# A change to a kernel

A Trainium2 kernel in raw Bass. Each change is traced through the code before it is run; then its result is given, and at the end why.

## The inputs

The reference program's inputs, by name, type and shape:

~~~text
x: float32 [1250, 512]
src: int32 [40000]
dst: int32 [40000]
edge_weight: float32 [40000]
L0_gnn_W_self: float32 [512, 512]
L0_gnn_W_neigh: float32 [512, 512]
L0_gnn_bias: float32 [512]
L0_gnn_gamma: float32 [512]
L0_gnn_beta: float32 [512]
L0_mix_Wq: float32 [512, 512]
L0_mix_bq: float32 [512]
L0_mix_Wk: float32 [512, 512]
L0_mix_bk: float32 [512]
L0_mix_Wv: float32 [512, 512]
L0_mix_bv: float32 [512]
L0_mix_Wo: float32 [512, 512]
L0_mix_bo: float32 [512]
L0_mix_W1: float32 [512, 256]
L0_mix_b1: float32 [256]
L0_mix_W2: float32 [256, 512]
L0_mix_b2: float32 [512]
L0_mix_g1: float32 [512]
L0_mix_be1: float32 [512]
L0_mix_g2: float32 [512]
L0_mix_be2: float32 [512]
L0_ffn_Wg: float32 [512, 16]
L0_ffn_bg: float32 [16]
L0_ffn_We: float32 [16, 512, 512]
L0_ffn_be: float32 [16, 512]
L1_gnn_W_conv: float32 [512, 128]
L1_gnn_b_conv: float32 [128]
L1_gnn_W_lin: float32 [128, 512]
L1_gnn_b_lin: float32 [512]
L1_mix_Wq: float32 [512, 512]
L1_mix_bq: float32 [512]
L1_mix_Wk: float32 [512, 512]
L1_mix_bk: float32 [512]
L1_mix_Wv: float32 [512, 512]
L1_mix_bv: float32 [512]
L1_mix_Wo: float32 [512, 512]
L1_mix_bo: float32 [512]
L1_mix_temperature: float32 [1]
L1_ffn_ln_g: float32 [512]
L1_ffn_ln_b: float32 [512]
L1_ffn_w_r: float32 [8, 512]
L1_ffn_b_r: float32 [8]
L1_ffn_W1: float32 [8, 512, 2048]
L1_ffn_b1: float32 [8, 2048]
L1_ffn_W2: float32 [8, 2048, 512]
L1_ffn_b2: float32 [8, 512]
~~~

## The kernel

This version passes the check below. Parts that the changes do not touch are left out, as marked.

~~~python
import math
from contextlib import ExitStack, contextmanager
import concourse.bass as bass
from concourse import mybir
ALU = mybir.AluOpType
ACT = mybir.ActivationFunctionType
F32 = mybir.dt.float32
F32R = mybir.dt.float32r
I32 = mybir.dt.int32
U32 = mybir.dt.uint32
BF16 = mybir.dt.bfloat16
AX_X = mybir.AxisListType.X
P = 128
D = 512
KD = D // P
NODES = 1250
NT = 125
T = NODES // NT
HEADS, DH = 8, 64
# ... lines 20 to 26 stand in the diff
NG = (EDGES + NB * (GROUP - 1)) // GROUP
NG += NG % 2
CHUNKS = GROUP // P
SLOTS_PER_P = NG * CHUNKS
ONE_HOT = T * BUCKET
# ... lines 32 to 45 stand in the diff
GCN = 128
SLOT_TILES = (2 * NODES + EXPERTS * (P - 1)) // P
class Steps:
    def __init__(self, engine, semaphore):
        self.engine, self.semaphore = engine, semaphore
        self.before, self.done, self.round, self.per_round = 0, 0, None, 0
# ... lines 52 to 55 left out
    def step(self, instruction):
        instruction.then_inc(self.semaphore, 1)
        self.done += 1
    def settle(self):
        self.engine.wait_ge(self.semaphore, self.count())
    def link(self, instruction):
        self.step(instruction)
        self.settle()
    @contextmanager
    def rounds(self, n, per_round):
        self.before, self.done = self.before + self.done, 0
        with self.engine.Fori(0, n) as j:
            self.round, self.per_round = j, per_round
            yield j
            assert self.done == per_round, (self.done, per_round)
        self.before, self.done, self.round = self.before + n * per_round, 0, None
def staggered(steps, per_round, first, second, third, n=T, ways=2):
# ... lines 73 to 78 left out
    rounds = (n - 3) // ways
# ... lines 80 to 91 left out
def in_turn(first, third, n, ways):
    for t in range(n + 2):
        if t < n:
            first(t, t % ways)
        if t >= 2:
            third(t - 2, (t - 2) % ways)
# ... lines 98 to 101 left out
def tile(a, t):
    return a[0:NT, t, :] if isinstance(t, int) else a[0:NT, bass.ds(t, 1), :].squeeze(1)
def column(a, t):
    return a[0:NT, t:t + 1] if isinstance(t, int) else a[0:NT, bass.ds(t, 1)]
ROW_CUTS = (slice(0, 112), slice(112, NT))
# ... lines 107 to 112 left out
class Memory:
    def __init__(self, nc, stack, prefix=""):
        self.nc, self.stack, self.prefix, self.numbers = nc, stack, prefix, []
        if prefix:
            stack.callback(self.clear)
    def sb(self, name, shape, dtype=F32):
        return self.stack.enter_context(self.nc.sbuf_tensor(self.prefix + name, shape, dtype))
    def psum(self, name, shape, dtype=F32):
        return self.stack.enter_context(self.nc.psum_tensor(self.prefix + name, shape, dtype))
    def sem(self, name):
        semaphore = self.stack.enter_context(self.nc.semaphore(self.prefix + name))
        self.numbers.append(semaphore.num)
        return semaphore
    def clear(self):
        first = self.numbers[0]
        for i, number in enumerate(self.numbers):
            if i + 1 == len(self.numbers) or self.numbers[i + 1] != number + 1:
                self.nc.gpsimd.sem_clear(range(first, number + 1))
                first = self.numbers[min(i + 1, len(self.numbers) - 1)]
class Norm:
    def __init__(self, m, name):
        self.stats = m.sb(name + "_stats", [P, T, 6])
        self.mean, self.diff, self.var, self.std, self.rstd = (
            m.sb(f"{name}_{n}", [P, T]) for n in ("mean", "diff", "var", "std", "rstd"))
        self.var_ready = m.sem(name + "_var_ready")
        self.std_ready = m.sem(name + "_std_ready")
    def tile_stats(self, t):
        return self.stats[0:NT, t, :] if isinstance(t, int) else self.stats[0:NT, bass.ds(t, 1), :].squeeze(1)
    def all_stats(self, nc, steps, x):
        with steps.rounds(T // 2, 2) as j:
            for u in range(2):
                t = j * 2 + u
                steps.step(nc.vector.bn_stats(tile(self.stats, t), tile(x, t)))
        steps.settle()
    def variance(self, nc, steps, t=None):
        v = nc.vector
        mean, diff, var, std, rstd = (a[0:NT, :] if t is None else column(a, t)
                                      for a in (self.mean, self.diff, self.var, self.std, self.rstd))
        stats = self.stats[0:NT] if t is None else self.tile_stats(t)
# ... lines 152 to 164 left out
        steps.link(v.tensor_tensor(rstd, rstd, std, ALU.mult))
    def root(self, nc, act, t=None):
        act.wait_ge(self.var_ready, 1 if t is None else t + 1)
        std, var = (a[0:NT, :] if t is None else column(a, t) for a in (self.std, self.var))
        nc.scalar.activation(std, var, ACT.Sqrt).then_inc(self.std_ready, 1)
# ... lines 170 to 210 stand in the diff
                                  (self.weight, "edge_weight", s["loaded"])):
            sp.dma_start(to[:, 0:FULL], A[name][0:FULL * P].rearrange("(p e) -> p e", e=FULL)).then_inc(arrived, 16)
# ... lines 213 to 246 stand in the diff
                    self.records[0:rows, e, :], None).then_inc(g.scattered, 16)
        pool.wait_ge(g.scattered, 16 * (FULL + 1))
    def mark(self, nc, dve, c):
        s, v, r = self.s, nc.vector, slice(0, P)
        v.memset(self.dst_i[:, FULL:EP], DST).then_inc(s["padded"], 1)
        v.memset(self.src_i[:, FULL:EP], 0).then_inc(s["padded"], 1)
        v.memset(self.weight[:, FULL:EP], 0.0).then_inc(s["padded"], 1)
        dve.wait_ge(s["dst_loaded"], 32)
# ... lines 255 to 343 stand in the diff
        self.x, self.xn = None, m.sb("xn_rows", [P, T, D])
        self.ones, self.ident = m.sb("ones", [P, P]), m.sb("ident", [P, P])
        self.before, self.iota = m.sb("before", [P, P]), m.sb("iota", [P, ONE_HOT])
        self.slots, self.gates = m.sb("slots", [P, 2, T], U32), m.sb("gates", [P, 2, T])
        self.from_slots, self.in_last = m.sb("from_slots", [P, 2, T], U32), m.sb("in_last", [P, T])
        self.dinv = m.sb("dinv", [P, T])
        self.group_offset = m.sb("group_offset", [1, NG], I32)
        self.x_loaded = m.sem("x_loaded")
# ... lines 352 to 358 stand in the diff
        self.slot_rows = nc.dram_tensor("slot_rows", (self.slot_tiles * P, D), F32).ap()
        self.slot_out = nc.dram_tensor("slot_out", ((SLOT_TILES + 1) * P, D), F32).ap()
def load_matrix(sp, buffer, matrix, arrived):
# ... lines 362 to 379 stand in the diff
        beta = m.sb("beta", [P, D])
        cut = Cut(arena)
        qkv = cut.take(3, T, D)
        q, k, v_ = (qkv[:, i] for i in range(3))
        work, work2, wo, w1, w2, mixed_w = (cut.take(*shape) for shape in (
            (2, D), (2, D), (KD, D), (KD, 2 * P), (2, D), (KD, D)))
        kv_t, k_sum, q_sum, b2 = cut.take(KD, P), cut.take(D), cut.take(D), cut.take(D)
# ... lines 387 to 391 left out
        after = Cut(arena[:, 2 * T * DST + T * D:])
# ... lines 393 to 395 left out
        turned = m.sb("turned", [P, 2, KD, NT])
        hidden = m.sb("hidden", [P, 2, 2, NT])
        sink, source = m.sb("sink", [P, T, HEADS]), m.sb("source", [P, T, HEADS])
        to_sink, to_source = m.sb("to_sink", [P, T, HEADS]), m.sb("to_source", [P, T, HEADS])
        share, e_sum = m.sb("share", [P, T, HEADS]), m.sb("e_sum", [P, HEADS])
        n1, n2, n3 = Norm(m, "n1"), Norm(m, "n2"), Norm(m, "n3")
        banks = m.psum("banks", [P, 8, D])
# ... lines 403 to 410 stand in the diff
                 "cleared act_cleared d_in d_turned d_ready d_done d_out f_in f_turned f_ready h_done h_ready f_done f_out chain")
        s = {n: m.sem(n) for n in names.split()}
        block = stack.enter_context(nc.Block(no_gpsimd_drain=True))
        side_out = w["Wv"]
        late_turned, late_bank = k[:, 0:2, 0:KD * NT], banks[:, 7, 0:KD * NT]
        late_outputs = (ps_k, ps_q)
        def out(ps, t_rows=NT):
            return ps[0:NT, :]
        @block.sync
        def _(sp):
# ... lines 421 to 429 left out
            sp.dma_start(b1[:], A["L0_mix_b1"].rearrange("(k p) -> p k", p=P), allow_slow_non_contiguous=True).then_inc(s["weights"], 16)
            sp.wait_ge(s["weights"], 16 * 17)
            sp.wait_ge(g.x_loaded, 32)
            sp.wait_ge(s["v_done"], T + 2)
            sp.wait_ge(s["q_out"], T + 1)
# ... lines 435 to 441 stand in the diff
                         positions.zeros[:].unsqueeze(1).broadcast_to([P, SLOT_TILES + 1, D])).then_inc(positions.s["zeroed"], 16)
            for t in range(T):
                for i, to in enumerate((g.neighbour, g.own)):
                    sp.wait_ge(s["side_copied"], 2 * t + i + 1)
                    for cut in ROW_CUTS:
                        sp.dma_start(to[tile_rows(cut, t)], side_out[cut, 2 * (t % 2) + i, :]).then_inc(s[f"side_stored{t % 2}"], 16)
# ... lines 448 to 451 left out
        def _(pool):
# ... lines 453 to 460 left out
            nc.gpsimd.memset(b2, 0.0).then_inc(s["cleared"], 1)
            pool.wait_ge(s["cleared"], 1 + T + 1)
        @block.vector
        def _(dve):
            v = nc.vector
# ... lines 466 to 484 stand in the diff
                c.link(n2.apply(nc, work[r, u, :], tile(g.xn, t), t))
                c.link(v.tensor_tensor(work[r, u, :], work[r, u, :], rows["g1"][r, :], ALU.mult))
                v.tensor_tensor(work[r, u, :], work[r, u, :], rows["be1"][r, :], ALU.add).then_inc(s["in_ready"], 1)
            def add_bias(name, ps, to, t):
                dve.wait_ge(s[name + "_done"], t + (3 if name == "v" else 1))
                v.tensor_tensor(tile(to, t), out(ps), rows["b" + name][r, :], ALU.add).then_inc(s[name + "_out"], 1)
# ... lines 491 to 597 left out
            for t in range(T):
                if t + 3 < T:
                    prepare_ff(t + 3, (t + 1) % 2)
                if t == T - 1:
                    dve.wait_ge(s["f_turned"], T + 2)
                    c.settle()
                    c.step(v.memset(arena[:, 3 * T * D:3 * T * D + 3 * D], 0.0))
                add_up(t, t % 2)
            c.settle()
            c.link(v.memset(work2[:, 1, :], 0.0))
# ... lines 608 to 614 stand in the diff
                act.wait_ge(used, t + 1)
                nc.scalar.copy(turned[:, u].rearrange("p k n -> p (k n)"), ps_t[:, u, 0:KD * NT]).then_inc(ready, 1)
            def evacuate(t, u):
                copy_turned(s["turned_out"], s["turned_ready"], s["v_done"], t, u)
# ... lines 619 to 697 left out
        def _(pe):
            for n in ("turned_out", "v_done", "scaled_used", "w_used", "d_turned", "d_done", "f_turned", "h_done", "f_done"):
                pe.sem_inc(s[n], 2)
            pe.sem_inc(s["q_out"], 1)
            pe.sem_inc(s["k_out"], 1)
            pe.sem_inc(s["v_out"], 1)
# ... lines 704 to 709 left out
            ones = g.ones[0:NT, :]
# ... lines 711 to 795 left out
            def late_side(t, part):
# ... lines 797 to 804 left out
                weight, ps = w[("Wq", "Wk")[part]], late_outputs[part]
# ... lines 806 to 838 left out
            for t in range(T):
# ... lines 840 to 843 left out
                    ff_down(t - 1, (t - 1) % 2)
                for part in SIDE_IN_FF.get(t, ()):
                    late_side(*part)
            ff_down(T - 1, (T - 1) % 2)
# ... lines 848 to 854 stand in the diff
        edges = m.sb("edges", [P, SLOTS_PER_P, 4])
        to = m.sb("to", [P, BUFS, CHUNKS, ONE_HOT], F32R)
        row, row_high, row_low = (m.sb(n, [P, BUFS, CHUNKS, P], F32R) for n in ("row", "row_high", "row_low"))
        ps = m.psum("ps", [P, BUFS, 2, 512])
# ... lines 859 to 876 stand in the diff
            sp.dma_start(edges[:, 0:cut], sorted_edges[:, 0:cut]).then_inc(first_loaded, 16)
            sp.dma_start(edges[:, cut:], sorted_edges[:, cut:]).then_inc(loaded, 16)
            sp.wait_ge(loaded, 16)
            for cut in ROW_CUTS:
                sp.dma_start(g.xn[cut], g.neighbour.rearrange("(t p) d -> p t d", p=NT)[cut]).then_inc(arrived, 16)
# ... lines 882 to 884 left out
            sp.dma_start(x.gate_b[:], A["L0_ffn_bg"].rearrange("(e a) -> e a", a=1)).then_inc(arrived, 16)
            sp.wait_ge(arrived, 80)
        @block.gpsimd
        def _(pool):
            pool.wait_ge(first_loaded, 16)
            def build_rows(t, u):
# ... lines 891 to 904 stand in the diff
            dve.wait_ge(first_loaded, 16)
            def build_columns(t, u):
                if t == FIRST:
                    dve.wait_ge(loaded, 16)
# ... lines 909 to 915 stand in the diff
                at = dve.value_load(g.group_offset[0:1, t:t + 1] if isinstance(t, int)
                                    else g.group_offset[0:1, bass.ds(t, 1)], min_val=0, max_val=DST - BUCKET)
                dve.wait_ge(used, t + (BUFS + 1))
                dve.wait_ge(added, t + BUFS)
                part = totals[:, :, :, bass.ds(at, BUCKET)]
                v.tensor_tensor(part, part, ps[:, u, :, 0:ONE_HOT].rearrange("p m (b n) -> p m b n", b=T), ALU.add).then_inc(added, 1)
# ... lines 922 to 929 left out
        def _(act):
            act.wait_ge(first_loaded, 16)
            def scale(t, u):
                if is_tile(t, FIRST):
                    act.wait_ge(loaded, 16)
# ... lines 935 to 943 stand in the diff
        def _(pe):
            pe.sem_inc(used, BUFS)
            pe.sem_inc(added, BUFS)
            def product(t, u):
                pe.wait_ge(columns_made, t + 1)
                pe.wait_ge(added, t + 1)
                pe.wait_ge(rows_made, t + 1)
# ... lines 951 to 957 stand in the diff
                                     stop=(c == CHUNKS - 1))
                last.then_inc(used, 1)
            staggered(Steps(pe, chain), 0, nothing, product, nothing, NG, BUFS)
FT = DFF // P
FC = DFF // D
HALF = KD * DFF
class Experts:
    def __init__(self, nc, A, stack, arena):
        m = Memory(nc, stack, "ex_")
        self.up, self.down = A["L1_ffn_W1"], A["L1_ffn_W2"]
        self.weights = arena
        self.b1, self.turned = m.sb("b1", [P, EXPERTS * FT]), m.sb("turned", [P, KD, P])
        self.ends, self.low_end = m.sb("ends", [P, EXPERTS], I32), m.sb("low_end", [P, 1], I32)
        self.gate_b = m.sb("gate_b", [EXPERTS_0, 1])
        self.ln_g, self.ln_b = m.sb("ln_g", [P, KD]), m.sb("ln_b", [P, KD])
        self.expert_of, self.buffer_of = m.sb("expert_of", [P, SLOT_TILES], I32), m.sb("buffer_of", [P, SLOT_TILES], I32)
        self.loaded = {(u, part): m.sem(f"loaded{u}_{part}") for u in range(2) for part in ("up", "down")}
    def load(self, sp, e, u):
        up, down = (w[e] if isinstance(e, int) else w[bass.ds(e, 1)].squeeze(0) for w in (self.up, self.down))
        at = 2 * u * HALF
# ... lines 978 to 990 left out
class Scalars:
    def __init__(self, m, name):
        self.stats, self.both = m.sb(name + "_stats", [P, 2, 6]), m.sb(name + "_both", [P, T, 2])
        self.value, self.y, self.off = (m.sb(f"{name}_{n}", [P, 2]) for n in ("value", "y", "off"))
        self.half_i = m.sb(name + "_half_i", [P, 2], I32)
        self.roots, self.lift = m.sb(name + "_roots", [P, T, 2]), m.sb(name + "_lift", [P, T])
    def mean(self, t):
        return self.both[0:NT, t, 0:1]
    def rstd(self, t):
# ... lines 1000 to 1014 left out
    def take(self, v, c, x, t):
        self.moments(v, c, x, t)
        self.one_root(v, c, t)
# ... lines 1018 to 1022 left out
    def lifted(self, v, t):
# ... lines 1024 to 1041 left out
        last = nc.scalar.activation(out[:, k, :], turned[:, k, :], ACT.Identity, bias=x.ln_b[:, k:k + 1], scale=x.ln_g[:, k:k + 1])
    return last
def nodes(nc, A, g, x, arena, weights, counts, h):
    with ExitStack() as stack:
        m = Memory(nc, stack, "no_")
        def at(first, *shape):
            size = math.prod(shape)
            part = arena[:, first:first + size]
# ... lines 1050 to 1064 left out
        past = sums[:, 800:800 + SLOT_TILES * EXPERTS].rearrange("p (s e) -> p s e", e=EXPERTS)
# ... lines 1066 to 1069 left out
        normed, turned = m.sb("normed", [P, 2, D]), m.sb("turned", [P, 2, KD * NT])
        qw, kw, both = m.sb("qw", [P, 2, D]), m.sb("kw", [P, 2, D]), m.sb("both", [P, D])
        scaled, turned_row, b1_rows, conv_spread = kw, qw, both[:, 0:P], both[:, P:2 * P]
# ... lines 1073 to 1082 left out
        qk, q_sum, k_sum, sink, alloc, comp, scale, tmp = small
# ... lines 1084 to 1088 left out
        in_tiles, ends, first_slot = (m.sb(n, [P, EXPERTS]) for n in ("in_tiles", "ends", "first_slot"))
        spare, last_tile = sums[:, 1200:1200 + 2 * T].rearrange("p (n t) -> p n t", n=2), total
        in_tiles_i, tile_expert = m.sb("in_tiles_i", [P, EXPERTS], I32), m.sb("tile_expert", [P, SLOT_TILES])
        n1 = Scalars(m, "n1")
        whole, shift = m.sb("whole", [P, T]), m.sb("shift", [P, T])
        banks = m.psum("banks", [P, 8, D])
# ... lines 1095 to 1102 left out
        block = stack.enter_context(nc.Block(no_gpsimd_drain=True))
# ... lines 1104 to 1108 left out
        def _(sp):
# ... lines 1110 to 1141 left out
        def _(pool):
# ... lines 1143 to 1163 left out
        def _(act):
# ... lines 1165 to 1169 left out
            def ec_normal(t):
# ... lines 1171 to 1173 left out
                nc.scalar.activation(normed[r, t % 2, :], tile(g.x, t), ACT.Identity, bias=column(n1.lift, t),
                                     scale=n1.rstd(t)).then_inc(s["ec_normed"], 1)
# ... lines 1176 to 1208 left out
            def lift(t):
                act.wait_ge(s["h_ready"], t + 1)
                nc.scalar.activation(tile(g.xn, t), tile(g.x, t), ACT.Identity, bias=column(shift, t),
                                     scale=n1.second(t)).then_inc(s["rows_made"], 1)
# ... lines 1213 to 1229 left out
            c = Steps(dve, s["chain"])
# ... lines 1231 to 1585 left out
                turn_tile(("row", t), tile(g.xn, t))
# ... lines 1587 to 1606 left out
        turned, hidden_t = x.turned, m.sb("hidden_t", [P, FT, P])
# ... lines 1608 to 1615 left out
        block = stack.enter_context(nc.Block(no_gpsimd_drain=True))
# ... lines 1617 to 1796 left out
        arena = Memory(nc, stack).sb("arena", [P, 2 * 2 * HALF])
        weights, counts = (arena[:, i * T * DST:(i + 1) * T * DST].rearrange("p (t n) -> p t n", t=T) for i in range(2))
# ... lines 1799 to 1807 left out
def kernel(**inputs):
# ... lines 1809 to 1814 left out
    for name, a in inputs.items():
# ... lines 1816 to 1820 left out
        A[name] = nc.dram_tensor(name, a.shape, _mybir.dt.from_np(a.dtype), kind="ExternalInput").ap()
    A["out"] = nc.dram_tensor("out", (NODES, D), F32, kind="ExternalOutput").ap()
# ... lines 1823 to 1825 left out
~~~

## The check

Each version is built for the chip and then run in the instruction-level simulator with its race detector on. The run must end, and the outputs must be finite and agree with the reference within bounds. A version can fail by a data race, a semaphore race, a deadlock, NaN or inf, wrong values, a read of memory that it has not written, or a refusal by the build. The simulator fills memory that was never written with NaN and refuses most reads of bytes that still belong to an earlier tile.

## Change 1, to the kernel above

~~~diff
--- before.py
+++ after.py
@@ -20,7 +20,8 @@
 LN_EPS = 1e-5
 FLOW_EPS = 1e-6
 EDGES = 40000
-EP = EDGES // NT
+BANK = 12
+EP = -(-EDGES // (P * BANK)) * BANK
 BUCKET = 32
 NB = -(-NODES // BUCKET)
 GROUP = 512
@@ -32,14 +33,19 @@
 FULL = EDGES // P
 REST = EDGES - FULL * P
 DST = NB * BUCKET
-SECTION = 40
-SECTIONS = EP // SECTION
 BANKS = 4
+SECTION = BANKS * BANK
 SIDE = (3, 6)
 SIDE_IN_ATTEND = {0: ((6, "turn"),), 1: ((6, 0),), 3: ((6, 1), (7, "turn")), 5: ((7, 0),), 7: ((7, 1), (8, "turn"))}
 SIDE_BEHIND_ATTEND = ((8, 0), (8, 1), (9, "turn"))
 SIDE_IN_FF = {2: ((9, 0),), 4: ((9, 1),)}
-BANK = SECTION // BANKS
+BLOCKS = EP // BANK
+QUARTERS = 4
+QUARTER = NB // QUARTERS
+CELL = QUARTER * BANK
+UNITS = [(0, 0, 1), (0, 1, BANKS)] + [(n, 0, min(BANKS, BLOCKS - n * BANKS)) for n in range(1, -(-BLOCKS // BANKS))]
+MADE = 17
+TIMES, SHIFT = 8389, 20
 EXPERTS_0 = 16
 EXPERTS = 8
 DFF = 2048
@@ -170,41 +176,57 @@
     def apply(self, nc, out, x, t):
         return nc.vector.tensor_scalar(out, x, column(self.mean, t), column(self.rstd, t),
                                        ALU.subtract, ALU.mult)
+class Cut:
+    def __init__(self, arena):
+        self.arena, self.used = arena, 0
+    def take(self, *shape):
+        size = math.prod(shape)
+        part = self.arena[:, self.used:self.used + size]
+        self.used += size
+        if len(shape) == 1:
+            return part
+        if len(shape) == 2:
+            return part.rearrange("p (a b) -> p a b", a=shape[0])
+        return part.rearrange("p (a b c) -> p a b c", a=shape[0], b=shape[1])
 class Positions:
-    def __init__(self, nc, m, qkv, work, work2, turned, mixed_w, k_sum, q_sum, kv_t, banks):
-        flat = qkv[:].rearrange("p a t d -> p (a t d)")
-        half = NB * EP // 2
-        self.hot = flat[:, 0:half].bitcast(BF16).rearrange("p (b e) -> p b e", b=NB)
-        self.base_row = flat[0:2, half:2 * half].bitcast(BF16).rearrange("p (b e) -> p b e", b=NB)
-        self.chosen = flat[:, 2 * half:2 * half + NB * SECTION].rearrange("p (j b e) -> p j b e", j=BANKS, b=NB)
+    def __init__(self, nc, m, qkv, work, work2, turned, mixed_w, banks):
+        cut = Cut(qkv[:].rearrange("p a t d -> p (a t d)"))
+        self.hot = cut.take(NB * EP // 2).bitcast(BF16).rearrange("p (k n) -> p k n", k=BLOCKS)
+        self.chosen = cut.take(BANKS, NB * BANK)
+        self.same, self.from_own, self.from_bucket = (cut.take(CELL)[0:CELL] for _ in range(3))
+        self.resume, self.upto, self.minus, self.prefix, self.over = (
+            cut.take(QUARTERS, BLOCKS)[0:CELL] for _ in range(5))
+        self.prefix_i = cut.take(QUARTERS, BLOCKS)[0:CELL].bitcast(I32)
+        self.base_h = cut.take(QUARTERS * BLOCKS)[0:CELL].bitcast(BF16).rearrange("p (h q k) -> p h q k", h=2, q=QUARTERS)
+        self.ident_h = cut.take(P // 2).bitcast(BF16)
+        self.past = cut.take(QUARTERS, NG)[0:CELL]
+        self.first_rows, self.first_row = cut.take(QUARTER)[0:CELL], cut.take(1)[0:CELL]
+        self.groups, self.own_groups, self.groups_upto, self.last = (cut.take(QUARTERS)[0:CELL] for _ in range(4))
+        self.groups_i = cut.take(QUARTERS)[0:CELL].bitcast(I32)
+        self.table = cut.take(NG)[0:1]
+        assert cut.used <= 3 * T * D
         pieces = []
         for buffer in (work[:].rearrange("p u d -> p (u d)"), work2[:].rearrange("p u d -> p (u d)"),
                        turned[:].rearrange("p u k n -> p (u k n)")):
             pieces += [buffer[:, i * EP:(i + 1) * EP] for i in range(3)]
         self.src_i, self.dst_i, self.bucket_i, self.low_i = (p.bitcast(I32) for p in pieces[:4])
         self.weight, self.low, self.block, self.src_f, self.rank = pieces[4:9]
+        self.block_i = self.block.bitcast(I32)
         self.fill = mixed_w[:].rearrange("p k d -> p (k d)")[:, 0:SLOTS_PER_P * 4].rearrange("p (s f) -> p s f", f=4)
         self.high_r = m.sb("high_r", [P, EP], F32R)
         self.bucket = m.sb("bucket", [P, EP], BF16)
         self.before, self.ones = m.sb("before_h", [P, P], BF16), m.sb("ones_h", [P, P], BF16)
         self.zeros = m.sb("zeros", [P, D])
         self.records, self.edge_slot = m.sb("records", [P, EP, 4]), m.sb("edge_slot", [P, EP], U32)
-        self.ones_e, self.ends, self.base = self.rank[0:NB], k_sum[0:NB, 0:EP], q_sum[0:NB, 0:EP]
-        self.base_i = kv_t[0:NB].rearrange("p k n -> p (k n)")[:, 0:EP].bitcast(I32)
-        self.base_h = m.sb("base_h", [NB, 2, EP], BF16)
-        self.groups, self.groups_i, self.first, self.last = (
-            m.sb("groups", [NB, 1]), m.sb("groups_i", [NB, 1], I32), m.sb("first", [NB, 1]), m.sb("last", [NB, 1]))
-        self.past, self.table = k_sum[0:NB, EP:EP + NG], q_sum[0:1, EP:EP + NG]
         self.slot_i = m.sb("slot_i", [P, 2, SECTION], I32)
         self.ps = banks.rearrange("p (u j) n -> p u j n", u=2)
-        self.ps_total = banks[0:NB, 0, 0:EP]
-        self.ps_first, self.ps_table = banks[0:NB, 1, 0:1], banks[0:1, 2, 0:NG]
-        names = ("padded dst_loaded loaded made filled zeroed hot_made totalled grouped offset past_made tabled base_made base_stored "
-                 "base_loaded placed taken slots_made chain")
+        self.ps_count, self.ps_prefix = (banks[0:CELL, bank, 0:QUARTERS * BLOCKS].rearrange("p (q k) -> p q k", q=QUARTERS)
+                                         for bank in (4, 6))
+        self.ps_total, self.ps_first = banks[0:CELL, 5, 0:QUARTERS], banks[0:CELL, 7, 0:QUARTERS]
+        self.ps_table = banks[0:1, 0, 0:NG]
+        names = ("padded dst_loaded loaded made filled zeroed hot_made counted cumulated negated totalled prefixed grouped offset "
+                 "past_made tabled base_made placed taken slots_made chain")
         self.s = {n: m.sem("po_" + n) for n in names.split()}
-    def section(self, a, n, j):
-        at = n * SECTION + j * BANK
-        return a[:, :, at:at + BANK]
     def load(self, sp, A, g):
         s = self.s
         for to, name, arrived in ((self.dst_i, "dst", s["dst_loaded"]), (self.src_i, "src", s["loaded"]),
@@ -213,34 +235,52 @@
             if name == "dst":
                 sp.wait_ge(s["padded"], 3)
             sp.dma_start(to[0:REST, FULL:FULL + 1], A[name][FULL * P:EDGES].rearrange("(p e) -> p e", e=1)).then_inc(arrived, 16)
+        sp.wait_ge(s["made"], 1)
+        sp.dma_start(g.sorted_edges.rearrange("(p s) f -> p s f", p=P), self.fill).then_inc(s["filled"], 16)
         for cut in ROW_CUTS:
             sp.dma_start(g.x[cut], A["x"].rearrange("(t p) d -> p t d", p=NT)[cut]).then_inc(g.x_loaded, 16)
-        sp.wait_ge(s["made"], 1)
-        sp.dma_start(g.sorted_edges.rearrange("(p s) f -> p s f", p=P), self.fill).then_inc(s["filled"], 16)
     def constants(self, nc, pool, g):
         s = self.s
         nc.gpsimd.memset(self.fill, -1.0).then_inc(s["made"], 1)
         nc.gpsimd.memset(self.ones[:], 1.0).then_inc(s["made"], 1)
         nc.gpsimd.memset(g.ones[:], 1.0).then_inc(s["made"], 1)
-        pool.wait_ge(s["made"], 3)
+        nc.gpsimd.memset(g.ident[:], 0.0).then_inc(s["made"], 1)
+        nc.gpsimd.memset(self.zeros[:], 0.0).then_inc(s["made"], 1)
+        nc.gpsimd.memset(self.resume, 1.0).then_inc(s["made"], 1)
+        pool.wait_ge(s["made"], 6)
         nc.gpsimd.affine_select(out=self.before[:], in_=self.ones[:], compare_op=ALU.is_gt, fill=0.0, base=0,
                                 pattern=[[1, P]], channel_multiplier=-1).then_inc(s["made"], 1)
+        cells = g.ones[0:CELL, 0:CELL].rearrange("p (b e) -> p b e", b=QUARTER)
+        same, from_own = (a.rearrange("p (b e) -> p b e", b=QUARTER) for a in (self.same, self.from_own))
+        nc.gpsimd.affine_select(out=same, in_=cells, compare_op=ALU.is_ge, fill=0.0, base=0,
+                                pattern=[[-BANK, QUARTER], [0, BANK]], channel_multiplier=1).then_inc(s["made"], 1)
+        nc.gpsimd.affine_select(out=g.ident[:], in_=g.ident[:], compare_op=ALU.not_equal, fill=1.0, base=0,
+                                pattern=[[-1, P]], channel_multiplier=1).then_inc(s["made"], 1)
+        nc.gpsimd.affine_select(out=self.first_rows, in_=self.zeros[0:CELL, 0:QUARTER], compare_op=ALU.not_equal, fill=1.0,
+                                base=0, pattern=[[-BANK, QUARTER]], channel_multiplier=1).then_inc(s["made"], 1)
+        nc.gpsimd.affine_select(out=self.from_bucket.rearrange("p (b e) -> p b e", b=QUARTER),
+                                in_=self.zeros[0:CELL, 0:CELL].rearrange("p (b e) -> p b e", b=QUARTER),
+                                compare_op=ALU.is_gt, fill=-1.0, base=0,
+                                pattern=[[BANK, QUARTER], [0, BANK]], channel_multiplier=-1).then_inc(s["made"], 1)
+        nc.gpsimd.memset(self.resume[:, :, 0:1], 0.0).then_inc(s["made"], 1)
+        pool.wait_ge(s["made"], 12)
+        nc.gpsimd.affine_select(out=same, in_=same, compare_op=ALU.is_ge, fill=0.0, base=BANK - 1,
+                                pattern=[[BANK, QUARTER], [0, BANK]], channel_multiplier=-1).then_inc(s["made"], 1)
+        nc.gpsimd.tensor_copy(self.ident_h, g.ident[:]).then_inc(s["made"], 1)
         nc.gpsimd.affine_select(out=g.before[:], in_=g.ones[:], compare_op=ALU.is_gt, fill=0.0, base=0,
                                 pattern=[[1, P]], channel_multiplier=-1).then_inc(s["made"], 1)
         nc.gpsimd.iota(g.iota[:], pattern=[[1, ONE_HOT]], base=0, channel_multiplier=0,
                        allow_small_or_imprecise_dtypes=True).then_inc(s["made"], 1)
-        nc.gpsimd.memset(g.ident[:], 0.0).then_inc(s["made"], 1)
-        pool.wait_ge(s["made"], 7)
-        nc.gpsimd.affine_select(out=g.ident[:], in_=g.ident[:], compare_op=ALU.not_equal, fill=1.0, base=0,
-                                pattern=[[-1, P]], channel_multiplier=1).then_inc(s["made"], 1)
-        nc.gpsimd.memset(self.zeros[:], 0.0).then_inc(s["made"], 1)
-        pool.wait_ge(s["made"], 9)
+        pool.wait_ge(s["made"], 13)
+        nc.gpsimd.affine_select(out=from_own, in_=same, compare_op=ALU.is_ge, fill=0.0, base=0,
+                                pattern=[[-BANK, QUARTER], [-1, BANK]], channel_multiplier=1).then_inc(s["made"], 1)
+        pool.wait_ge(s["made"], MADE)
     def scatter(self, nc, pool, g):
         s = self.s
         pool.wait_ge(s["filled"], 16)
-        for n in range(SECTIONS):
-            pool.wait_ge(s["slots_made"], n + 1)
-            for e in range(n * SECTION, min((n + 1) * SECTION, FULL + 1)):
+        for i, (n, first, last) in enumerate(UNITS):
+            pool.wait_ge(s["slots_made"], i + 1)
+            for e in range(n * SECTION + first * BANK, min(n * SECTION + last * BANK, FULL + 1)):
                 rows = P if e < FULL else REST
                 nc.gpsimd.indirect_dma_start(
                     g.sorted_edges, bass.IndirectOffsetOnAxis(ap=self.edge_slot[0:rows, e:e + 1], axis=0),
@@ -255,89 +295,123 @@
         c.link(v.tensor_scalar(self.bucket_i[r], self.dst_i[r], 5, None, ALU.logical_shift_right))
         c.link(v.tensor_copy(self.bucket[r], self.bucket_i[r]))
         for b in range(NB):
-            last = v.tensor_scalar(self.hot[r, b, :], self.bucket[r], float(b), None, ALU.is_equal)
-        last.then_inc(s["hot_made"], 1)
-    def record(self, nc, dve, c, g):
+            last = v.tensor_scalar(self.hot[r, :, b * BANK:(b + 1) * BANK], self.bucket[r].rearrange("p (k e) -> p k e", k=BLOCKS),
+                                   float(b), None, ALU.is_equal)
+            if b % QUARTER == QUARTER - 1:
+                last.then_inc(s["hot_made"], 1)
+    def record_weights(self, nc, dve, c):
         s, v, r = self.s, nc.vector, slice(0, P)
-        records, block, src_f = self.records, self.block, self.src_f
-        c.step(v.memset(block, 0.0))
-        c.step(v.memset(self.ones_e, 1.0))
-        c.step(v.tensor_scalar(self.low_i[r], self.dst_i[r], BUCKET - 1, None, ALU.bitwise_and))
         dve.wait_ge(s["loaded"], 64)
         c.step(v.tensor_copy(self.high_r[r], self.weight[r]))
-        c.link(v.tensor_copy(src_f[r], self.src_i[r]))
-        c.step(v.tensor_copy(self.low[r], self.low_i[r]))
-        c.step(v.tensor_copy(records[r, :, 2], self.high_r[r]))
-        c.step(v.tensor_tensor(records[r, :, 3], self.weight[r], self.high_r[r], ALU.subtract))
-        for n in range(1, T):
-            c.link(v.scalar_tensor_tensor(block[r], src_f[r], float(NT * n), block[r], ALU.is_ge, ALU.add))
-        c.step(v.scalar_tensor_tensor(records[r, :, 0], block[r], -float(NT), src_f[r], ALU.mult, ALU.add))
-        c.link(v.scalar_tensor_tensor(records[r, :, 1], block[r], float(BUCKET), self.low[r], ALU.mult, ALU.add))
+        c.step(v.tensor_copy(self.src_f[r], self.src_i[r]))
+        c.step(v.tensor_scalar(self.low_i[r], self.dst_i[r], BUCKET - 1, None, ALU.bitwise_and))
+        c.step(v.tensor_scalar(self.block_i[r], self.src_i[r], TIMES, None, ALU.mult))
+        c.settle()
+        c.step(v.tensor_copy(self.records[r, :, 2], self.high_r[r]))
+        c.step(v.tensor_tensor(self.records[r, :, 3], self.weight[r], self.high_r[r], ALU.subtract))
+    def record_places(self, nc, dve, c):
+        v, r, records = nc.vector, slice(0, P), self.records
+        c.step(v.tensor_scalar(self.block_i[r], self.block_i[r], SHIFT, None, ALU.logical_shift_right))
+        c.link(v.tensor_copy(self.low[r], self.low_i[r]))
+        c.link(v.tensor_copy(self.block[r], self.block_i[r]))
+        c.step(v.scalar_tensor_tensor(records[r, :, 0], self.block[r], -float(NT), self.src_f[r], ALU.mult, ALU.add))
+        c.link(v.scalar_tensor_tensor(records[r, :, 1], self.block[r], float(BUCKET), self.low[r], ALU.mult, ALU.add))
     def bases(self, nc, dve, c, g):
         s, v = self.s, nc.vector
+        dve.wait_ge(s["made"], MADE)
+        c.link(v.reduce_sum(self.first_row, self.first_rows, AX_X))
+        dve.wait_ge(s["counted"], 1)
+        flat = [a.rearrange("p q k -> p (q k)") for a in (self.upto, self.resume, self.ps_count, self.minus)]
+        v.tensor_tensor_scan(flat[0], flat[1], flat[2], 0.0, ALU.mult, ALU.add).then_inc(s["cumulated"], 1)
+        v.tensor_scalar(flat[3], flat[2], -1.0, None, ALU.mult).then_inc(s["negated"], 1)
         dve.wait_ge(s["totalled"], 1)
-        c.link(v.tensor_tensor_scan(self.ends, self.ones_e, self.ps_total, 0.0, ALU.mult, ALU.add))
-        c.link(v.tensor_scalar(self.groups[:], self.ends[:, EP - 1:EP], float(GROUP - 1), None, ALU.add))
-        c.link(v.tensor_copy(self.groups_i[:], self.groups[:]))
-        c.link(v.tensor_scalar(self.groups_i[:], self.groups_i[:], 9, None, ALU.logical_shift_right))
-        v.tensor_copy(self.groups[:], self.groups_i[:]).then_inc(s["grouped"], 1)
+        c.link(v.tensor_scalar(self.groups, self.ps_total, float(GROUP - 1), None, ALU.add))
+        c.link(v.tensor_copy(self.groups_i, self.groups))
+        c.link(v.tensor_scalar(self.groups_i, self.groups_i, 9, None, ALU.logical_shift_right))
+        c.link(v.tensor_copy(self.groups, self.groups_i))
+        v.tensor_scalar(self.own_groups, self.groups, self.first_row[:, 0:1], None, ALU.mult).then_inc(s["grouped"], 1)
+        dve.wait_ge(s["grouped"], 1)
+        v.tensor_tensor_scan(self.groups_upto, g.ones[0:CELL, 0:QUARTERS], self.own_groups, 0.0, ALU.mult,
+                             ALU.add).then_inc(s["grouped"], 1)
+        dve.wait_ge(s["prefixed"], 1)
+        c.link(v.tensor_copy(self.prefix_i, self.ps_prefix))
+        c.link(v.tensor_scalar(self.prefix_i, self.prefix_i, 255, None, ALU.bitwise_and))
+        c.link(v.tensor_copy(self.base_h[:, 1], self.prefix_i))
+        c.link(v.tensor_tensor(self.over, self.ps_prefix, self.base_h[:, 1], ALU.subtract))
         dve.wait_ge(s["offset"], 1)
-        c.step(v.tensor_tensor(self.last[:], self.ps_first, self.groups[:], ALU.add))
-        c.link(v.tensor_scalar(self.first[:], self.ps_first, float(GROUP), None, ALU.mult))
-        c.link(v.scalar_tensor_tensor(self.base, self.ends, self.first[:, 0:1], self.ps_total, ALU.add, ALU.subtract))
-        c.link(v.tensor_copy(self.base_i, self.base))
-        c.link(v.tensor_scalar(self.base_i, self.base_i, 255, None, ALU.bitwise_and))
-        c.link(v.tensor_copy(self.base_h[:, 1, :], self.base_i))
-        v.tensor_tensor(self.base_h[:, 0, :], self.base, self.base_h[:, 1, :], ALU.subtract).then_inc(s["base_made"], 1)
-        v.tensor_scalar(self.past, g.iota[0:NB, 0:NG], self.last[:, 0:1], None, ALU.is_ge).then_inc(s["past_made"], 1)
+        first = self.ps_first.unsqueeze(2).broadcast_to([CELL, QUARTERS, BLOCKS])
+        v.scalar_tensor_tensor(self.base_h[:, 0], first, float(GROUP), self.over, ALU.mult, ALU.add).then_inc(s["base_made"], 1)
+        c.link(v.tensor_tensor(self.last, self.ps_first, self.groups, ALU.add))
+    def count_groups(self, nc, dve, g):
+        v, s = nc.vector, self.s
+        for q in range(QUARTERS):
+            v.tensor_scalar(self.past[:, q, :], g.iota[0:CELL, 0:NG], self.last[:, q:q + 1], None,
+                            ALU.is_ge).then_inc(s["past_made"], 1)
+    def take_table(self, nc, dve, c, g):
+        v, s = nc.vector, self.s
         dve.wait_ge(s["tabled"], 1)
         c.link(v.tensor_scalar(self.table, self.ps_table, float(NB - 1), float(BUCKET), ALU.min, ALU.mult))
-        v.tensor_copy(g.group_offset[0:1, :], self.table).then_inc(s["taken"], 2)
-    def move_bases(self, act, cell):
-        s = self.s
-        act.wait_ge(s["base_made"], 1)
-        act.dma_start(cell.rearrange("h (b e) -> b h e", b=NB), self.base_h[:]).then_inc(s["base_stored"], 16)
-        act.wait_ge(s["base_stored"], 16)
-        act.dma_start(self.base_row.rearrange("h b e -> h (b e)"), cell).then_inc(s["base_loaded"], 16)
-    def ranks(self, nc, dve, c, g):
+        c.link(v.tensor_copy(g.group_offset[0:1, :], self.table))
+    def ranks(self, nc, dve, c, units):
         s, v, r = self.s, nc.vector, slice(0, P)
-        for n in range(SECTIONS):
-            at = slice(n * SECTION, (n + 1) * SECTION)
-            dve.wait_ge(s["placed"], n + 1)
-            hot = self.hot[r, :, at].rearrange("p b (j e) -> p j b e", j=BANKS)
-            ps = self.ps[r, n % 2, :, 0:NB * BANK].rearrange("p j (b e) -> p j b e", b=NB)
-            c.step(v.tensor_tensor(self.chosen[r], ps, hot, ALU.mult))
-            c.settle()
+        for i in units:
+            n, first, last = UNITS[i]
+            size = (last - first) * BANK
+            at = slice(n * SECTION + first * BANK, n * SECTION + last * BANK)
+            dve.wait_ge(s["placed"], i + 1)
+            chosen = self.chosen[r, 0:last - first]
+            v.tensor_tensor(chosen, self.ps[r, n % 2, first:last, 0:NB * BANK], self.hot[r, n * BANKS + first:n * BANKS + last],
+                            ALU.mult).then_inc(s["taken"], 1)
+            dve.wait_ge(s["taken"], i + 1)
             rank = self.rank[r, at]
-            v.reduce_sum(rank.rearrange("p (j e) -> p j e", j=BANKS), self.chosen[r].rearrange("p j b e -> p j e b"),
-                         AX_X).then_inc(s["taken"], 1)
-            dve.wait_ge(s["taken"], n + 3)
-            rank_i, low = self.slot_i[r, 0, :], self.slot_i[r, 1, :]
+            c.link(v.reduce_sum(rank.rearrange("p (j e) -> p j e", j=last - first), chosen.rearrange("p j (b e) -> p j e b", b=NB),
+                                AX_X))
+            rank_i, low = self.slot_i[r, 0, 0:size], self.slot_i[r, 1, 0:size]
             c.link(v.tensor_copy(rank_i, rank))
             c.step(v.tensor_scalar(low, rank_i, P - 1, None, ALU.bitwise_and))
             c.link(v.tensor_scalar(rank_i, rank_i, 7, None, ALU.logical_shift_right))
             v.scalar_tensor_tensor(self.edge_slot[r, at], low, float(SLOTS_PER_P), rank_i,
                                    ALU.mult, ALU.add).then_inc(s["slots_made"], 1)
-            dve.wait_ge(s["slots_made"], n + 1)
+            dve.wait_ge(s["slots_made"], i + 1)
     def count(self, pe, g):
         s = self.s
-        pe.wait_ge(s["made"], 9)
-        pe.wait_ge(s["hot_made"], 1)
-        for e in range(EP):
-            last = pe.matmul(self.ps_total[:, e:e + 1], self.hot[0:P, :, e], self.ones[0:P, 0:1], start=True, stop=True)
-        last.then_inc(s["totalled"], 1)
-        pe.wait_ge(s["grouped"], 1)
-        pe.matmul(self.ps_first, g.before[0:NB, 0:NB], self.groups[:], start=True, stop=True).then_inc(s["offset"], 1)
-        pe.wait_ge(s["past_made"], 1)
-        pe.matmul(self.ps_table, g.ones[0:NB, 0:1], self.past, start=True, stop=True).then_inc(s["tabled"], 1)
-        pe.wait_ge(s["base_loaded"], 16)
-        for n in range(SECTIONS):
-            pe.wait_ge(s["taken"], n + 1 if n > 1 else 2)
-            for j in range(BANKS):
-                out = self.ps[0:P, n % 2, j, 0:NB * BANK].rearrange("p (b e) -> p b e", b=NB)
-                pe.matmul(out, self.before[0:P, 0:P], self.section(self.hot[0:P], n, j), start=True, stop=False)
-                last = pe.matmul(out, self.ones[0:2, 0:P], self.section(self.base_row, n, j), start=False, stop=True)
-            last.then_inc(s["placed"], 1)
+        pe.wait_ge(s["made"], MADE)
+        for q in range(QUARTERS):
+            pe.wait_ge(s["hot_made"], q + 1)
+            for k in range(BLOCKS):
+                last = pe.matmul(self.ps_count[:, q, k:k + 1],
+                                 self.hot[0:P, k, q * CELL:(q + 1) * CELL],
+                                 self.ones[0:P, 0:1], start=True, stop=True)
+        last.then_inc(s["counted"], 1)
+        pe.wait_ge(s["cumulated"], 1)
+        pe.matmul(self.ps_total, self.same, self.upto[:, :, BLOCKS - 1], start=True, stop=True).then_inc(s["totalled"], 1)
+        prefix = self.ps_prefix.rearrange("p q k -> p (q k)")
+        pe.matmul(prefix, self.same, self.upto.rearrange("p q k -> p (q k)"), start=True, stop=False)
+        pe.wait_ge(s["negated"], 1)
+        pe.matmul(prefix, self.from_own, self.minus.rearrange("p q k -> p (q k)"), start=False,
+                  stop=True).then_inc(s["prefixed"], 1)
+        pe.wait_ge(s["grouped"], 2)
+        pe.matmul(self.ps_first, self.from_bucket, self.own_groups, start=True, stop=False)
+        pe.matmul(self.ps_first, g.ones[0:CELL, 0:CELL], self.groups_upto, start=False, stop=True).then_inc(s["offset"], 1)
+        pe.wait_ge(s["base_made"], 1)
+        pe.wait_ge(s["past_made"], QUARTERS)
+        for i, (n, first, last) in enumerate(UNITS):
+            if n > 1:
+                pe.wait_ge(s["taken"], n)
+            for j in range(first, last):
+                bank = self.ps[0:P, n % 2, j, 0:NB * BANK]
+                pe.matmul(bank, self.before[0:P, 0:P], self.hot[0:P, n * BANKS + j], start=True, stop=False, skip_group_check=True)
+                for q in range(QUARTERS):
+                    for h in range(2):
+                        base = self.base_h[:, h, q, n * BANKS + j:n * BANKS + j + 1]
+                        placed = pe.matmul(bank[:, q * CELL:(q + 1) * CELL], base.broadcast_to([CELL, P]),
+                                           self.ident_h[0:CELL, 0:CELL], start=False,
+                                           stop=(h == 1), skip_group_check=True)
+            placed.then_inc(s["placed"], 1)
+        pe.wait_ge(s["taken"], len(UNITS) - 1)
+        for q in range(QUARTERS):
+            last = pe.matmul(self.ps_table, self.first_row, self.past[:, q, :], start=(q == 0), stop=(q == QUARTERS - 1))
+        last.then_inc(s["tabled"], 1)
 class Shared:
     def __init__(self, nc, stack):
         m = Memory(nc, stack)
@@ -352,7 +426,6 @@
         self.scattered, self.rows_scattered = m.sem("scattered"), m.sem("rows_scattered")
         self.low_gathered, self.gathered = ([m.sem(f"{n}{t}") for t in range(T)] for n in ("low_gathered", "gathered"))
         self.slot_tiles = SLOT_TILES + 2
-        self.edge_base = nc.dram_tensor("edge_base", (2, NB * EP), BF16).ap()
         self.neighbour = nc.dram_tensor("neighbour", (NODES, D), F32).ap()
         self.own = nc.dram_tensor("own", (NODES, D), F32).ap()
         self.sorted_edges = nc.dram_tensor("sorted_edges", (NG * GROUP, 4), F32).ap()
@@ -362,18 +435,6 @@
     sp.dma_start(buffer[:], matrix.rearrange("(k p) n -> p k n", p=P)).then_inc(arrived, 16)
 def load_row(sp, buffer, vector, arrived):
     sp.dma_start(buffer[:], vector.partition_broadcast(P)).then_inc(arrived, 16)
-class Cut:
-    def __init__(self, arena):
-        self.arena, self.used = arena, 0
-    def take(self, *shape):
-        size = math.prod(shape)
-        part = self.arena[:, self.used:self.used + size]
-        self.used += size
-        if len(shape) == 1:
-            return part
-        if len(shape) == 2:
-            return part.rearrange("p (a b) -> p a b", a=shape[0])
-        return part.rearrange("p (a b c) -> p a b c", a=shape[0], b=shape[1])
 def flow_attention(nc, A, g, arena):
     with ExitStack() as stack:
         m = Memory(nc, stack, "fa_")
@@ -403,8 +464,9 @@
         ps_t = banks[:, 0:2, :]
         ps_a, ps_b, ps_c, ps_k, ps_q = (banks[:, i, :] for i in range(2, 7))
         ps_e = banks[:, 7, 0:HEADS]
-        positions = Positions(nc, m, qkv, work, work2, turned, mixed_w, k_sum, q_sum, kv_t, banks[:])
-        names = ("weights in_ready turned_out turned_ready q_done k_done v_done q_out k_out v_out q_ready k_ready "
+        positions = Positions(nc, m, qkv, work, work2, turned, mixed_w, banks[:])
+        lift = m.sb("lift", [P, T])
+        names = ("weights lifted normed in_ready turned_out turned_ready q_done k_done v_done q_out k_out v_out q_ready k_ready "
                  "q_summed k_summed sums_done sums_out scaled_ready scaled_used sums2_done sums2_out allocated exponent clipped "
                  "w_ready w_used kv_done kv_out mix_done mix_out x1_ready "
                  "late_weights side_turned side_ready side_done side_copied side_stored0 side_stored1 "
@@ -435,7 +497,7 @@
             load_matrix(sp, w["Wq"], A["L0_gnn_W_neigh"], s["late_weights"])
             load_matrix(sp, w["Wk"], A["L0_gnn_W_self"], s["late_weights"])
             load_row(sp, rows["bq"], A["L0_gnn_bias"], s["late_weights"])
-            sp.wait_ge(positions.s["made"], 9)
+            sp.wait_ge(positions.s["made"], MADE)
             sp.dma_start(g.slot_rows.rearrange("(n p) d -> p n d", p=P),
                          positions.zeros[:].unsqueeze(1).broadcast_to([P, g.slot_tiles, D])).then_inc(positions.s["zeroed"], 16)
             sp.dma_start(g.slot_out.rearrange("(n p) d -> p n d", p=P),
@@ -466,19 +528,22 @@
             c = Steps(dve, s["chain"])
             r = slice(0, NT)
             positions.mark(nc, dve, c)
-            positions.record(nc, dve, c, g)
-            dve.wait_ge(g.x_loaded, 32)
+            positions.record_weights(nc, dve, c)
+            positions.bases(nc, dve, c, g)
+            positions.count_groups(nc, dve, g)
+            positions.record_places(nc, dve, c)
+            positions.ranks(nc, dve, c, range(len(UNITS) - 1))
+            dve.wait_ge(g.x_loaded, 16 * len(ROW_CUTS))
             n1.all_stats(nc, c, g.x)
             n1.variance(nc, c)
-            positions.bases(nc, dve, c, g)
-            with c.rounds(T // 2, 2) as j:
-                for u in range(2):
-                    t = j * 2 + u
-                    c.step(n1.apply(nc, tile(g.xn, t), tile(g.x, t), t))
+            v.scalar_tensor_tensor(lift[r], n1.mean[r], -1.0, n1.rstd[r], ALU.mult, ALU.mult).then_inc(s["lifted"], 1)
+            positions.ranks(nc, dve, c, [len(UNITS) - 1])
+            for t in range(T):
+                dve.wait_ge(s["normed"], t + 1)
+                c.step(v.bn_stats(tile(n2.stats, t), tile(g.xn, t)))
             c.settle()
-            n2.all_stats(nc, c, g.xn)
             n2.variance(nc, c)
-            positions.ranks(nc, dve, c, g)
+            positions.take_table(nc, dve, c, g)
             dve.wait_ge(s["weights"], 16 * 17)
             def prepare(t, u):
                 dve.wait_ge(s["turned_out"], t + 1)
@@ -608,7 +673,10 @@
         @block.scalar
         def _(act):
             n1.root(nc, act)
-            positions.move_bases(act, g.edge_base)
+            for t in range(T):
+                act.wait_ge(s["lifted"], 1)
+                nc.scalar.activation(tile(g.xn, t), tile(g.x, t), ACT.Identity, bias=column(lift, t),
+                                     scale=column(n1.rstd, t)).then_inc(s["normed"], 1)
             n2.root(nc, act)
             def copy_turned(done, ready, used, t, u):
                 act.wait_ge(done, t + 3)
@@ -848,7 +916,7 @@
             pe.wait_ge(s["h_ready"], T * 2 + 2)
 def adjacency(nc, A, g, x, arena):
     BUFS = 4
-    POOL_LOW = 1
+    POOL_ROWS = 3
     FIRST = 6
     with ExitStack() as stack:
         m = Memory(nc, stack, "ad_")
@@ -859,18 +927,12 @@
         ps_w, ps_c = ps[:, :, 0, :], ps[:, :, 1, :]
         totals = arena[:, 0:2 * T * DST].rearrange("p (m b n) -> p m b n", m=2, b=T)
         weights = totals[:, 0]
-        first_loaded, loaded, columns_made, rows_made, scaled, low_scaled, used, added, chain, arrived = (m.sem(n) for n in (
-            "first_loaded", "loaded", "columns_made", "rows_made", "scaled", "low_scaled", "used", "added", "chain", "arrived"))
+        first_loaded, loaded, columns_made, rows_made, scaled, used, added, chain, arrived = (m.sem(n) for n in (
+            "first_loaded", "loaded", "columns_made", "rows_made", "scaled", "used", "added", "chain", "arrived"))
         block = stack.enter_context(nc.Block(no_gpsimd_drain=True))
         def field(t, c, f):
             s = t * CHUNKS + c
             return edges[:, s, f:f + 1] if isinstance(s, int) else edges[:, bass.ds(s, 1), f:f + 1].squeeze(1)
-        def pool_rows(t):
-            return 3 - t % 2
-        def over_columns(t, n, f):
-            s = t * CHUNKS + (CHUNKS - n)
-            part = edges[:, s:s + n, f] if isinstance(s, int) else edges[:, bass.ds(s, n), f]
-            return part.unsqueeze(2).broadcast_to([P, n, P])
         @block.sync
         def _(sp):
             sorted_edges, cut = g.sorted_edges.rearrange("(p s) f -> p s f", p=P), FIRST * CHUNKS
@@ -891,14 +953,11 @@
                 if t == FIRST:
                     pool.wait_ge(loaded, 16)
                 pool.wait_ge(used, t + 1)
-                for c in range(pool_rows(t)):
+                for c in range(POOL_ROWS):
                     last = nc.gpsimd.tensor_scalar(row[:, u, c, :], g.iota[:, 0:P], field(t, c, 0), None, ALU.is_equal)
                 last.then_inc(rows_made, 1)
-            def scale_low(t, u):
-                pool.wait_ge(columns_made, t + 1)
-                nc.gpsimd.tensor_tensor(row_low[:, u, CHUNKS - POOL_LOW:], row[:, u, CHUNKS - POOL_LOW:].bitcast(F32),
-                                        over_columns(t, POOL_LOW, 3), ALU.mult).then_inc(low_scaled, 1)
-            in_turn(build_rows, scale_low, NG, BUFS)
+            for t in range(NG):
+                build_rows(t, t % BUFS)
         @block.vector
         def _(dve):
             v = nc.vector
@@ -909,7 +968,7 @@
                 dve.wait_ge(used, t + 1)
                 for c in range(CHUNKS):
                     v.tensor_scalar(to[:, u, c, :], g.iota[:], field(t, c, 1), None, ALU.is_equal)
-                for c in range(pool_rows(t), CHUNKS):
+                for c in range(POOL_ROWS, CHUNKS):
                     last = v.tensor_scalar(row[:, u, c, :], g.iota[:, 0:P], field(t, c, 0), None, ALU.is_equal)
                 last.then_inc(columns_made, 1)
             def add(t, u):
@@ -935,9 +994,8 @@
                 act.wait_ge(rows_made, t + 1)
                 act.wait_ge(columns_made, t + 1)
                 for c in range(CHUNKS):
-                    last = nc.scalar.activation(row_high[:, u, c, :], row[:, u, c, :].bitcast(F32), ACT.Copy, scale=field(t, c, 2))
-                    if c < CHUNKS - POOL_LOW:
-                        nc.scalar.activation(row_low[:, u, c, :], row[:, u, c, :].bitcast(F32), ACT.Copy, scale=field(t, c, 3))
+                    nc.scalar.activation(row_high[:, u, c, :], row[:, u, c, :].bitcast(F32), ACT.Copy, scale=field(t, c, 2))
+                    last = nc.scalar.activation(row_low[:, u, c, :], row[:, u, c, :].bitcast(F32), ACT.Copy, scale=field(t, c, 3))
                 last.then_inc(scaled, 1)
             staggered(Steps(act, chain), 0, nothing, scale, nothing, NG, BUFS)
         @block.tensor
@@ -951,7 +1009,6 @@
                 for c in range(CHUNKS):
                     pe.matmul(ps_c[:, u, 0:ONE_HOT], row[:, u, c, :], to[:, u, c, :], start=(c == 0), stop=(c == CHUNKS - 1))
                 pe.wait_ge(scaled, t + 1)
-                pe.wait_ge(low_scaled, t + 1)
                 for c in range(CHUNKS):
                     pe.matmul(ps_w[:, u, 0:ONE_HOT], row_high[:, u, c, :], to[:, u, c, :], start=(c == 0), stop=False)
                     last = pe.matmul(ps_w[:, u, 0:ONE_HOT], row_low[:, u, c, :], to[:, u, c, :], start=False,
~~~

### Trace

1. Hunks in order.
   - Constants: EP, BANK=12, SECTION, BLOCKS, QUARTERS, CELL, UNITS, MADE, TIMES/SHIFT.
   - `Cut` moves above `Positions`. `Positions` gets a new layout, with PSUM homes in banks 4, 6, 5, 7 and `ps_table` in bank 0.
   - `load`: the fill DMA moves before the x loads. `constants`: new masks, counted on `made`. `scatter`: goes by UNITS.
   - `mark`, `record_weights`, `record_places`, `bases`, `count_groups`, `take_table`, `ranks`, `count`: new layout and semaphores. The DRAM round trip through `edge_base` is removed.
   - `flow_attention`: new DVE order, `lift`, `lifted`, `normed`; ACT writes `g.xn`.
   - `adjacency`: POOL_ROWS=3, `low_scaled` removed, ACT makes every `row_low`.

2. Sizes. 128*12 = 1536 and ceil(40000/1536) = 27, so EP = 324, BLOCKS = 27, FULL = 312, REST = 64. NB = 40, QUARTER = 10, CELL = 120. NG = 60440//512 = 118. Three pieces of 324 take 972, within 1000 for `turned` and 1024 for `work`. Cut total: 6480 + 1920 + 360 + 540 + 108 + 108 + 64 + 472 + 11 + 16 + 4 + 118 = 10201, under 15360. `base_h` is 108 words, or 216 bf16 = 2*4*27. The layout fits.

3. UNITS: (0,0,1), (0,1,4), then n = 1..6, with n=6 ending at min(4, 27-24) = 3. That is 8 units, indices 0..7. Scatter trips cover e = 0..11, 12..47, and so on, with the last 288..312: 313 DMAs, matching `16 * (FULL + 1)`.

4. Pool's `made`. Six memsets give 6. before, same, ident, first_rows, from_bucket and the `resume` column give 12. The second `same`, ident_h, g.before and iota give 16, and from_own gives 17 = MADE. Is `wait_ge(made, 13)` enough for from_own to read `same`? The 13th increment belongs to the second `same`, and the Trainium skill's GPSIMD page has each core take instructions in order, with completion requiring all eight cores. It closes.

5. Masks. `same` keeps 12b <= p <= 12b+11. from_own adds p >= 12b+e. from_bucket is -1 where p >= 12b. first_rows is 1 at p = 12b. Prefix = sum of `upto` over the bucket minus the counts with e' >= e, which is the number of edges in earlier columns. ps_first = groups of all quarters up to q minus those from bucket b onward: the exclusive offset. `resume` is 0 at each k=0, so the scan restarts per quarter. The arithmetic holds.

6. Source block. 1249*8389 = 10477861, below 2^24, so fp32 multiplication is exact. Shifted by 20 it gives 9; 124*8389 = 1040236 gives 0, and 125*8389 = 1048625 gives 1. Correct. The base halves: low is 0..255, high a multiple of 256 below 60416 (at most 236 units), exact in bf16.

7. DVE and PE in the bases. `hot_made` increments at b = 9, 19, 29, 39, and PE waits q+1. `counted`, `cumulated`, `negated`, `totalled`, `grouped` at 2, `prefixed` and `offset` each have a matching writer. DVE computes groups without needing anything PE makes later, so no cycle appears. Each VectorE instruction has at most one PSUM tensor input: the scan takes ps_count, `over` takes ps_prefix, base_h takes ps_first. Legal.

8. Can units over banks 4..7 destroy the counts? PE waits `base_made` 1 and `past_made` 4 before unit 0. The linked `self.last` read of ps_first precedes the `past_made` writes on DVE. All reads of banks 4..7 are over. Closed.

9. Bank reuse in the placement loop. `self.ps` maps u = n % 2 to banks 0-3 or 4-7. n=2 (i=3) waits `taken` 2: units 0 and 1 of n=0 are read. n=3 (i=4) waits 3: unit 2 is read. n=6 (i=7) waits 6: units 0..5, the last being n=4. Each wait covers its own buffer.

10. What follows the loop: `pe.wait_ge(s["taken"], len(UNITS) - 1)`, that is 7, then four matmuls into `self.ps_table`. Which bank, and who may still read it? `self.ps_table = banks[0:1, 0, 0:NG]` is bank 0, partition 0, columns 0..117. Unit 7 has n=6, 6 % 2 = 0 and j = 0..2, so its results lie in banks 0, 1, 2, and j=0 is bank 0, columns 0..479. Its reader is the DVE `v.tensor_tensor(chosen, self.ps[r, n % 2, first:last, ...], ...)` of `ranks` with i=7, which makes `taken` 8. The wait stops at 7, reached at unit 6 (n=5, banks 4-7). Nothing orders the table matmuls after the read of unit 7.

11. Could some other wait order them? DVE runs `positions.ranks(..., range(len(UNITS) - 1))`, reaching `taken` 7, then waits for x, runs n1 statistics and variance, and only then `positions.ranks(nc, dve, c, [len(UNITS) - 1])`. PE needs `first_row` and `past`, both finished long before. DVE waits only `placed` 8 before its read, which fires before the table matmuls. `tabled` is awaited only in `take_table`, after that read. So the pair has no order either way. The PE very likely writes first: columns 0..117 at partition 0 become table counts, and the ranks of edges 288..299 at partition 0 in buckets 0..9 are wrong. If they overlap in time, the Trainium skill's PSUM page makes it a bank collision, with no arbitration by the hardware.

12. Remaining places. `normed`/`lifted`: `variance` links rstd before `lift`, and ACT waits `lifted`; DVE waits `normed` t+1 before bn_stats of tile t. x is loaded before n1, so ACT's read of g.x is covered. `take_table` waits `tabled`, which needs only `taken` 7: no deadlock. `adjacency`: Pool builds rows 0..2, DVE row 3, ACT waits for both and its last row_low increments `scaled`; removing the `low_scaled` wait leaves nothing unordered, since ACT is FIFO.

13. Weighing. The layout, masks, counts and other handshakes hold. The fault is the table product in bank 0 released at `taken` 7 while unit 7 in that bank is still unread. It is unordered on every schedule. Wrong slot values would follow, yet the race detector meets the conflicting accesses first. The forecast is a data race between PE's write of `ps_table` and DVE's read of the last unit.

Verdict before the run: it fails with a data race (chance of passing: 4 in 100).

### Result

The version failed with a data race.

~~~text
PsumBankConflict: PSUM bank conflict (core 0): DVE READ(fa_banks) and the earlier PE WRITE(fa_banks) both use PSUM bank 0, partitions 0-31, and nothing orders them: the earlier instruction is PE instruction #360 and engine DVE is only synchronized with PE instructions through #356.
Prior Instruction I-2848 :  PE Matmult out=[dt.float32@fa_banks_set:[[4096, 1], [1, 118]]] in=[dt.float32@arena_set+9934:[[32768, 120], [1, 118]], dt.float32@arena_set+10062:[[32768, 120], [1, 1]]] start_tensor_calc=False stop_tensor_calc=True tile_size=(128, 32) tile_position=(0, 0)  update:S[fa_po_tabled]++1
Current Instruction I-1405 : DVE TensorTensor wait:S[fa_po_placed]>=8 out=[dt.float32@arena_set+6480:[[32768, 128], [1, 1440]]] in=[dt.float32@fa_banks_set:[[4096, 128], [512, 3], [1, 480]], dt.bfloat16@arena_set+11520:[[65536, 128], [1, 1440]]] op=AluOpType.mult  update:S[fa_po_taken]++1
~~~

## Trying a fix

Step 10 found this fault. PE #360 is the last `self.ps_table` matmul (118 columns, bank 0, incrementing `tabled`). DVE I-1405, waiting for `placed` 8, is unit 7's read. The wait at `taken` 7 omits it; the repair must wait for all eight reads.

~~~diff
--- before.py
+++ after.py
@@ -409,5 +409,5 @@
                                            stop=(h == 1), skip_group_check=True)
             placed.then_inc(s["placed"], 1)
-        pe.wait_ge(s["taken"], len(UNITS) - 1)
+        pe.wait_ge(s["taken"], len(UNITS))
         for q in range(QUARTERS):
             last = pe.matmul(self.ps_table, self.first_row, self.past[:, q, :], start=(q == 0), stop=(q == QUARTERS - 1))
~~~

The eighth increment of `taken` sits on the very multiply that reads bank 0 for unit 7, so the table matmuls now follow it. No cycle arises: that read needs only `placed` 8, issued before the wait, and DVE asks for `tabled` only later, in `take_table`. The count is exactly eight, and no space changes. The remaining risk is a second fault hidden behind this one, in the new masks, layout or `adjacency`. Chance of passing: 88 in 100.

The patched version passed the check.

The run confirms that the wait for the eighth `taken` orders the table product after unit 7's read; the patched version was not run on a chip. It cures the fault and keeps `ps_table` in bank 0. It gives up the table product's overlap with the DVE work before that read. "The repair must wait for all eight reads" is too strong: with the table in bank 3, last read by unit 5, `taken` 7 would do.

## Why change 1 failed

The deciding rule is in the Trainium skill's PSUM page: two engines on one bank and quadrant need an order between them, whichever bytes each touches.

In the first kernel the table had bank 2, but DVE read it before `then_inc(s["taken"], 2)`, and PE waited for `taken` 2 before placing any section.

A chip would be harmed: an early table write replaces placed sums still to be read, and an overlap is an unarbitrated collision (not run).

The trace in hindsight. The forecast before the first run was right, by the real cause. Step 10 decided it, and step 11 closed the other possible orderings.

One detail of step 11 is false: "the ranks of edges 288..299 at partition 0 in buckets 0..9 are wrong". The table fills 118 columns, 0 to 117, while ten buckets of 12 take 120. In bucket 9 only the edges 288 to 297 are hit; columns 118 and 119 are spared.

The patched version, which differs by one line, settles for this check the doubts closed in steps 2 to 9 and 12. That PE writes first was a guess about timing; the message names the PE write as the earlier one in the simulator, and on a chip the order was not run. No step named a second fault.

To carry over. When a product is moved behind a double-buffered PSUM loop and its wait stops short of the end, work out which banks and quadrants the units that may still be unread use. If the product writes one of them, it must wait for the last read there.
